# A change to a kernel

A Trainium2 kernel in raw Bass. Each change is traced through the code before it is run; then its result is given, and at the end why.

## The inputs

From the reference program:

~~~python
kernel_name = 'mk_seq_postln_d2_jaxref_r4_781a82'
~~~

The reference program's inputs, by name, type and shape:

~~~text
L0_attn_x: float32 [8, 512, 256]
L0_attn_in_proj_w: float32 [1024, 256]
L0_attn_conv_w: float32 [512, 1, 4]
L0_attn_conv_b: float32 [512]
L0_attn_x_proj_w: float32 [257, 512]
L0_attn_dt_proj_w: float32 [512, 1]
L0_attn_dt_proj_b: float32 [512]
L0_attn_A_log: float32 [1, 128]
L0_attn_norm_w: float32 [512]
L0_attn_out_proj_w: float32 [256, 512]
L0_ffn_w1_w: float32 [1024, 256]
L0_ffn_w1_s: float32 [1024]
L0_ffn_w2_w: float32 [1024, 256]
L0_ffn_w2_s: float32 [1024]
L0_ffn_h1_w: float32 [1024, 1024]
L0_ffn_h1_s: float32 [1024]
L0_ffn_h2_w: float32 [1024, 1024]
L0_ffn_h2_s: float32 [1024]
L0_ffn_w3_w: float32 [256, 1024]
L0_ffn_w3_s: float32 [256]
L1_attn_w_qkv: float32 [768, 256]
L1_attn_w_swiglu: float32 [512, 256]
L1_attn_w_out: float32 [256, 256]
L1_ffn_gate_w: float32 [256, 8]
L1_ffn_fc_w: float32 [8, 256, 1024]
L1_ffn_proj_w: float32 [8, 1024, 256]
~~~

## The kernel

This version passes the check below. Parts that the changes do not touch are left out, as marked.

~~~python
from contextlib import ExitStack
import concourse.bass as bass
from concourse import mybir
import numpy as np
F32 = mybir.dt.float32
BF16 = mybir.dt.bfloat16
U32 = mybir.dt.uint32
ALU = mybir.AluOpType
ACT = mybir.ActivationFunctionType
AX = mybir.AxisListType.X
P = 128
BATCH, SEQ, DIM = 8, 512, 256
INNER = 512
STATE = 128
TAPS = 4
HID = 1024
EXPERTS = 8
TT = SEQ // P
KD = DIM // P
KI = INNER // P
KH = HID // P
PARTS = 3
BLK = 32
BANK = 512
NORMS = 3
TILES = BATCH * TT
JOBS = 2 * BATCH + EXPERTS
RUN = JOBS - 1
LN_EPS = 1e-5
RMS_EPS = 1.1920929e-07
FIRST = 1
def hold(eng, passed):
    eng.sem_inc(passed, 1)
def project_phase(nc, bank, d, used):
    with ExitStack() as ctx:
        def sb(name, shape, dt=F32):
            return ctx.enter_context(nc.sbuf_tensor(name, shape, dt))
        counts = []
        def dma_sem(name):
            used.append(nc.alloc_semaphore(name))
            return used[-1]
        def sem(name):
            counts.append(dma_sem(name))
            return counts[-1]
        wx = sb("p_wx", [P, KD, INNER])
        wbc = sb("p_wbc", [P, KI, 2 * STATE + 1])
        cw = sb("p_cw", [P, KI, TAPS])
        cb = sb("p_cb", [P, KI])
        dtw = sb("p_dtw", [P, INNER])
        dtb = sb("p_dtb", [P, INNER])
        ident = sb("p_ident", [P, P])
        xT = sb("p_xT", [P, KD, SEQ])
        xpad = sb("p_xpad", [P, KI, SEQ + TAPS - 1])
        conv = sb("p_conv", [P, KI, SEQ])
        xc = sb("p_xc", [P, KI, SEQ])
        bc = sb("p_bc", [P, 2, SEQ])
        r = sb("p_r", [P, TT])
        pre = sb("p_pre", [P, TT, INNER])
        mag = sb("p_mag", [P, TT, INNER])
        one = sb("p_one", [P, TT, INNER])
        lnw = sb("p_lnw", [P, TT, INNER])
        val = sb("p_val", [P, 2, TT, INNER])
        rest = sb("p_rest", [P, 2, TT, INNER])
        part = sb("p_part", [P, 2, PARTS, TT, INNER], BF16)
        w_in = dma_sem("p_w_in")
        x_in = dma_sem("p_x_in")
        pad0 = sem("p_pad0")
        xi_ps = sem("p_xi_ps")
        xi_cp = sem("p_xi_cp")
        tap = sem("p_tap")
        xc_ok = sem("p_xc_ok")
        bc_ps = sem("p_bc_ps")
        bc_cp = sem("p_bc_cp")
        bc_free = sem("p_bc_free")
        part_free = sem("p_part_free")
        bc_out = dma_sem("p_bc_out")
        r_ps = sem("p_r_ps")
        r_cp = sem("p_r_cp")
        u_ps = sem("p_u_ps")
        pre_ok = sem("p_pre_ok")
        abs_ok = sem("p_abs_ok")
        exp_ok = sem("p_exp_ok")
        one_ok = sem("p_one_ok")
        ln_ok = sem("p_ln_ok")
        err_ok = sem("p_err_ok")
        log_ok = sem("p_log_ok")
        val_ok = sem("p_val_ok")
        hi_ok = sem("p_hi_ok")
        rest_ok = sem("p_rest_ok")
        mid_ok = sem("p_mid_ok")
        lo_ok = sem("p_lo_ok")
        part_out = dma_sem("p_part_out")
        U0 = 4
        block = ctx.enter_context(nc.Block())
        @block.sync
        def _(sp):
            for q in counts:
                sp.sem_inc(q, FIRST)
            for dst, src in ((wx, "wxT"), (cw, "conv_w"), (cb, "conv_b"), (wbc, "wbcT"),
                             (dtw, "dt_w"), (dtb, "dt_b"), (ident, "ident")):
                sp.dma_start(dst[:], d[src]).then_inc(w_in, 16)
            with sp.Fori(0, BATCH) as s:
                for c in range(2):
                    sp.wait_ge(bc_cp, FIRST + s * 2 + c + 1)
                    sp.dma_start(d["BC"][s * 2 + c], bc[:, c]).then_inc(bc_out, 16)
                sp.wait_ge(bc_out, 16 * 2 * (s + 1))
                sp.sem_inc(bc_free, 1)
                for v in range(2):
                    for c, ok in enumerate((hi_ok, mid_ok, lo_ok)):
                        sp.wait_ge(ok, FIRST + s * 2 + v + 1)
                        hold(sp, pad0)
                        sp.dma_start(d["STEP_SEQ"][v, c, s], part[:, v, c]).then_inc(part_out, 16)
                sp.wait_ge(part_out, 16 * 2 * PARTS * (s + 1))
                sp.sem_inc(part_free, 1)
        @block.gpsimd
        def _(pool):
            pool.dma_start(xT[:], d["xT"][0]).then_inc(x_in, 16)
            def cut(s):
                for v in range(2):
                    pool.wait_ge(mid_ok, FIRST + (s - 1) * 2 + v + 1)
                    pool.wait_ge(hi_ok, FIRST + s * 2 + v + 1)
                    pool.tensor_tensor(rest[:, v], val[:, v], part[:, v, 0], ALU.subtract).then_inc(rest_ok, 1)
                for v in range(2):
                    pool.wait_ge(mid_ok, FIRST + s * 2 + v + 1)
                    pool.wait_ge(rest_ok, FIRST + s * 2 + v + 1)
                    pool.tensor_tensor(part[:, v, 2], rest[:, v], part[:, v, 1], ALU.subtract).then_inc(lo_ok, 1)
            def load(s):
                pool.wait_ge(xi_ps, FIRST + s * KI)
                pool.dma_start(xT[:], d["xT"][s]).then_inc(x_in, 16)
            load(1)
            with pool.Fori(1, BATCH - 1) as s:
                load(s + 1)
                cut(s - 1)
            cut(BATCH - 2)
            cut(BATCH - 1)
        @block.tensor
        def _(pe):
            pe.wait_ge(w_in, 16 * 7)
            def inner(s):
                pe.wait_ge(x_in, 16 * (s + 1))
                pe.wait_ge(xi_cp, FIRST + s * KI)
                for e in range(KI):
                    for k in range(KD):
                        mm = pe.matmul(bank[:, e], wx[:, k, e * P:(e + 1) * P], xT[:, k],
                                       start=(k == 0), stop=(k == KD - 1))
                    mm.then_inc(xi_ps, 1)
            def products(s):
                pe.wait_ge(val_ok, FIRST + s * 2)
                pe.wait_ge(xc_ok, FIRST + (s + 1) * KI)
                for i in range(TT):
                    for k in range(KI):
                        mm = pe.matmul(bank[:, U0 + 2, i:i + 1], xc[:, k, i * P:(i + 1) * P], wbc[:, k, 0:1],
                                       start=(k == 0), stop=(k == KI - 1))
                mm.then_inc(r_ps, 1)
                for c in range(2):
                    for k in range(KI):
                        mm = pe.matmul(bank[:, U0 + c], wbc[:, k, 1 + c * STATE:1 + (c + 1) * STATE],
                                       xc[:, k], start=(k == 0), stop=(k == KI - 1))
                    mm.then_inc(bc_ps, 1)
                for i in (3, 2, 0, 1):
                    if i < 2:
                        pe.wait_ge(bc_cp, FIRST + s * 2 + i + 1)
                    if i == 2:
                        pe.wait_ge(r_cp, FIRST + s + 1)
                    for k in range(KI):
                        mm = pe.transpose(bank[:, U0 + i, k * P:(k + 1) * P], xc[:, k, i * P:(i + 1) * P],
                                          ident[:])
                mm.then_inc(u_ps, 1)
            inner(0)
            with pe.Fori(0, BATCH - 1) as s:
                inner(s + 1)
                products(s)
            products(BATCH - 1)
        @block.scalar
        def _(act):
            def inner(s):
                act.wait_ge(pad0, FIRST + 1)
                act.wait_ge(tap, FIRST + s * KI * TAPS)
                for e in range(KI):
                    act.wait_ge(xi_ps, FIRST + s * KI + e + 1)
                    act.activation(xpad[:, e, TAPS - 1:], bank[:, e], ACT.Copy).then_inc(xi_cp, 1)
            def silu(s):
                act.wait_ge(u_ps, FIRST + s)
                for e in range(KI):
                    act.wait_ge(tap, FIRST + (s * KI + e + 1) * TAPS)
                    act.activation(xc[:, e], conv[:, e], ACT.Silu).then_inc(xc_ok, 1)
            def b_and_c(s):
                act.wait_ge(bc_free, FIRST + s)
                for c in range(2):
                    act.wait_ge(bc_ps, FIRST + s * 2 + c + 1)
                    act.activation(bc[:, c], bank[:, U0 + c], ACT.Copy).then_inc(bc_cp, 1)
            def softplus(s):
                act.wait_ge(pre_ok, FIRST + (s + 1) * TT)
                act.wait_ge(log_ok, FIRST + s)
                act.activation(mag[:], pre[:], ACT.Abs).then_inc(abs_ok, 1)
                act.wait_ge(abs_ok, FIRST + s + 1)
                act.activation(mag[:], mag[:], ACT.Exp, scale=-1.0).then_inc(exp_ok, 1)
                act.wait_ge(one_ok, FIRST + s + 1)
                act.activation(lnw[:], one[:], ACT.Ln).then_inc(ln_ok, 1)
            def first_parts(s):
                act.wait_ge(part_free, FIRST + s)
                for v in range(2):
                    act.wait_ge(val_ok, FIRST + s * 2 + v + 1)
                    act.activation(part[:, v, 0], val[:, v], ACT.Copy).then_inc(hi_ok, 1)
            def second_parts(s):
                for v in range(2):
                    act.wait_ge(rest_ok, FIRST + s * 2 + v + 1)
                    act.activation(part[:, v, 1], rest[:, v], ACT.Copy).then_inc(mid_ok, 1)
            inner(0)
            silu(0)
            b_and_c(0)
            with act.Fori(1, BATCH) as s:
                inner(s)
                softplus(s - 1)
                silu(s)
                first_parts(s - 1)
                b_and_c(s)
                second_parts(s - 1)
            softplus(BATCH - 1)
            first_parts(BATCH - 1)
            second_parts(BATCH - 1)
        @block.vector
        def _(dve):
            dve.memset(xpad[:, :, 0:TAPS - 1], 0.0).then_inc(pad0, 1)
            dve.wait_ge(w_in, 16 * 7)
            dve.wait_ge(pad0, FIRST + 1)
            def taps(s, e):
                if e == 0:
                    dve.wait_ge(xc_ok, FIRST + s * KI)
                dve.wait_ge(xi_cp, FIRST + s * KI + e + 1)
                for t in range(TAPS):
                    if t == 0:
                        dve.tensor_scalar(conv[:, e], xpad[:, e, 0:SEQ], cw[:, e, 0:1], cb[:, e:e + 1],
                                          ALU.mult, ALU.add).then_inc(tap, 1)
                    else:
                        dve.wait_ge(tap, FIRST + (s * KI + e) * TAPS + t)
                        dve.scalar_tensor_tensor(out=conv[:, e], in0=xpad[:, e, t:t + SEQ],
                                                 scalar=cw[:, e, t:t + 1], in1=conv[:, e],
                                                 op0=ALU.mult, op1=ALU.add).then_inc(tap, 1)
            def column(s):
                dve.wait_ge(r_ps, FIRST + s + 1)
                dve.tensor_copy(r[:, :], bank[:, U0 + 2, 0:TT]).then_inc(r_cp, 1)
            def argument(s):
                dve.wait_ge(r_cp, FIRST + s + 1)
                for i in range(TT):
                    dve.scalar_tensor_tensor(out=pre[:, i], in0=dtw[:], scalar=r[:, i:i + 1], in1=dtb[:],
                                             op0=ALU.mult, op1=ALU.add).then_inc(pre_ok, 1)
            def one_more(s):
                dve.wait_ge(exp_ok, FIRST + s + 1)
                dve.wait_ge(err_ok, FIRST + s)
                dve.tensor_scalar(one[:], mag[:], 1.0, None, ALU.add).then_inc(one_ok, 1)
            def lost(s):
                dve.wait_ge(one_ok, FIRST + s + 1)
                dve.wait_ge(ln_ok, FIRST + s + 1)
                dve.scalar_tensor_tensor(out=mag[:], in0=one[:], scalar=-1.0, in1=mag[:],
                                         op0=ALU.add, op1=ALU.subtract).then_inc(err_ok, 1)
            def steps(s):
                dve.wait_ge(err_ok, FIRST + s + 1)
                dve.tensor_tensor(lnw[:], lnw[:], mag[:], ALU.subtract).then_inc(log_ok, 1)
                dve.wait_ge(log_ok, FIRST + s + 1)
                dve.wait_ge(rest_ok, FIRST + s * 2)
                dve.scalar_tensor_tensor(out=val[:, 0], in0=pre[:], scalar=0.0, in1=lnw[:],
                                         op0=ALU.max, op1=ALU.add).then_inc(val_ok, 1)
                dve.wait_ge(val_ok, FIRST + s * 2 + 1)
                dve.wait_ge(u_ps, FIRST + s + 1)
                dve.tensor_tensor(val[:, 1], val[:, 0], bank[:, U0:], ALU.mult).then_inc(val_ok, 1)
            for e in range(KI):
                taps(0, e)
            column(0)
            argument(0)
            with dve.Fori(1, BATCH) as s:
                taps(s, 0)
                taps(s, 1)
                one_more(s - 1)
                taps(s, 2)
                taps(s, 3)
                lost(s - 1)
                steps(s - 1)
                column(s)
                argument(s)
            one_more(BATCH - 1)
            lost(BATCH - 1)
            steps(BATCH - 1)
LANES = 4
TEAMS = BATCH // LANES
GROUP = 4
CHUNKS = BLK // GROUP
UNITS = LANES * BLK
READS = LANES * CHUNKS
HALVES = 2
TURNS = SEQ // (HALVES * BLK)
POOL_COLS = 352
DT_BANKS, V_BANKS, Y_BANKS = 2, 4, LANES // 2
A_SLOTS = 8
H_SLOTS = 2 * LANES * GROUP
CREDIT = HALVES * UNITS
AHEAD = 2
STORES = Y_BANKS * GROUP
COPY_AT = (12, 19)
STORE_AT = tuple(range(24, 24 + 12 * STORES, 12))
def scan_phase(nc, bank, d, used):
    with ExitStack() as ctx:
        def sb(name, shape, dt=F32):
            return ctx.enter_context(nc.sbuf_tensor(name, shape, dt))
        def sem(name):
            used.append(nc.alloc_semaphore(name))
            return used[-1]
        pick = sb("s_pick", [P, BLK, P], BF16)
        a_log = sb("s_a_log", [P, 1])
        a_neg = sb("s_a_neg", [P, 2])
        step = sb("s_step", [P, HALVES, LANES, 2, INNER], BF16)
        bcol = sb("s_bcol", [P, HALVES, LANES, BLK])
        ccol = sb("s_ccol", [P, HALVES, LANES, BLK])
        cdiag = sb("s_cdiag", [P, HALVES, LANES, GROUP, CHUNKS, 32])
        decay = sb("s_decay", [P, A_SLOTS, INNER])
        kept = sb("s_kept", [P, LANES, INNER])
        h = sb("s_h", [P, H_SLOTS, INNER])
        y = sb("s_y", [P, Y_BANKS, INNER])
        w_in = sem("s_w_in")
        zeroed = sem("s_zeroed")
        a_ok = sem("s_a_ok")
        in_blk = [sem(f"s_in_blk{k}") for k in range(HALVES)]
        diag_ok = sem("s_diag_ok")
        dt_ps = sem("s_dt_ps")
        v_ps = sem("s_v_ps")
        decay_ok = sem("s_decay_ok")
        pool_kept = sem("s_pool_kept")
        dve_kept = sem("s_dve_kept")
        h_ok = sem("s_h_ok")
        h_zero = sem("s_h_zero")
        read_ok = sem("s_read_ok")
        y_cp = sem("s_y_cp")
        y_out = sem("s_y_out")
        filled = sem("s_filled")
        passed = sem("s_passed")
        sp_passed = sem("s_sp_passed")
        block = ctx.enter_context(nc.Block())
        DT0, V0, Y0 = 0, DT_BANKS, DT_BANKS + V_BANKS
        IN_ONE = LANES * (2 * PARTS + 2) * 16
        def turns(team, it):
            return team * TURNS + it
        @block.sync
        def _(sp):
            sp.dma_start(pick[:], d["pick"]).then_inc(w_in, 16)
            sp.dma_start(a_log[:], d["A_log"]).then_inc(w_in, 16)
            with sp.Fori(0, TEAMS) as team:
                with sp.Fori(0, TURNS) as it:
                    n = turns(team, it)
                    for k in range(HALVES):
                        sp.wait_ge(h_ok, n * (HALVES * UNITS) + CREDIT + (k + 1 - HALVES) * UNITS)
                        hold(sp, sp_passed)
                        sp.wait_ge(diag_ok, n * (HALVES * LANES) + CREDIT + (k + 1 - HALVES) * LANES)
                        hold(sp, sp_passed)
                        for b in range(LANES):
                            s = team * LANES + b
                            for v in range(2):
                                for c in range(PARTS):
                                    sp.dma_start(step[c * BLK:(c + 1) * BLK, k, b, v],
                                                 d["STEP_BLK"][v, c, s * (SEQ // BLK) + it * HALVES + k]
                                                 ).then_inc(in_blk[k], 16)
                            for c, dst in ((0, bcol), (1, ccol)):
                                sp.dma_start(dst[:, k, b],
                                             d["BC"][s * 2 + c, :, bass.ds((it * HALVES + k) * BLK, BLK)]
                                             ).then_inc(in_blk[k], 16)
        @block.tensor
        def _(pe):
            pe.sem_inc(read_ok, CREDIT - LANES)
            pe.wait_ge(w_in, 32)
            pe.wait_ge(zeroed, 3)
            for j in range(Y_BANKS):
                for q in range(GROUP):
                    pe.matmul(bank[q * 32:(q + 1) * 32, Y0 + j], cdiag[:, 0, 0, q, 0], h[:, 0],
                              start=True, stop=False)
            def read_out(n, g, b):
                k, c = g // CHUNKS % HALVES, g % CHUNKS
                pe.wait_ge(h_ok, n * (HALVES * UNITS) + CREDIT + (g + 1) * GROUP * LANES - LANES + b + 1)
                if c == 0:
                    pe.wait_ge(diag_ok, (n * HALVES + k) * LANES + CREDIT + b + 1)
                if c == 0 and b % 2 == 0:
                    pe.wait_ge(y_cp, (n * HALVES + k) * Y_BANKS + CREDIT + b // 2 + 1)
                for q in range(GROUP):
                    slot = ((g * GROUP + q) * LANES + b) % H_SLOTS
                    mm = pe.matmul(bank[q * 32:(q + 1) * 32, Y0 + b // 2], cdiag[:, k, b, q, c],
                                   h[:, slot], start=(c == 0 and b % 2 == 0),
                                   stop=(c == CHUNKS - 1 and b % 2 == 1))
                mm.then_inc(read_ok, 1)
            with pe.Fori(0, TEAMS) as team:
                with pe.Fori(0, TURNS) as it:
                    n = turns(team, it)
                    u0 = n * (HALVES * UNITS)
                    def broadcast_dt(u):
                        k, t, b = u // UNITS, u % UNITS // LANES, u % LANES
                        if u % UNITS == 0:
                            pe.wait_ge(in_blk[k], (n + 1) * IN_ONE)
                        pe.wait_ge(decay_ok, u0 + CREDIT + u + 1 - DT_BANKS)
                        pe.matmul(bank[:, DT0 + u % DT_BANKS], pick[:, t], step[:, k, b, 0],
                                  start=True, stop=True).then_inc(dt_ps, 1)
                    for u in range(AHEAD):
                        broadcast_dt(u)
                    for u in range(HALVES * UNITS):
                        k, t, b = u // UNITS, u % UNITS // LANES, u % LANES
                        if u + AHEAD < HALVES * UNITS:
                            broadcast_dt(u + AHEAD)
                        pe.wait_ge(h_ok, u0 + CREDIT + u + 1 - V_BANKS)
                        pe.matmul(bank[:, V0 + u % V_BANKS], pick[:, t], step[:, k, b, 1],
                                  start=True, stop=True).then_inc(v_ps, 1)
                        if b == LANES - 1:
                            g = k * CHUNKS + t // GROUP
                            if g:
                                read_out(n, g - 1, t % GROUP)
                            elif t == 0:
                                for q in range(LANES):
                                    read_out(n, -1, q)
            for b in range(LANES):
                read_out(TEAMS * TURNS, -1, b)
        @block.scalar
        def _(act):
            act.sem_inc(decay_ok, CREDIT)
            act.sem_inc(y_cp, CREDIT)
            act.dma_start(a_neg[:, 0:1], d["A_log"]).then_inc(y_out, 16)
            act.wait_ge(y_out, 16)
            act.wait_ge(w_in, 32)
            act.activation(a_neg[:, 0:1], a_log[:], ACT.Exp).then_inc(a_ok, 1)
            act.wait_ge(a_ok, 1)
            act.activation(a_neg[:, 1:2], a_neg[:, 0:1], ACT.Copy, scale=-1.0).then_inc(a_ok, 1)
            act.wait_ge(a_ok, 2)
            def y_copy(m, j):
                act.wait_ge(read_ok, m * READS + CREDIT - (LANES - 2 * j - 2))
                act.wait_ge(y_out, m * (STORES * 16) + 16)
                act.activation(y[:, j], bank[:, Y0 + j], ACT.Copy).then_inc(y_cp, 1)
            def y_store(m, i):
                j, q = i // GROUP, i % GROUP
                act.wait_ge(y_cp, m * Y_BANKS + CREDIT + j + 1)
                act.dma_start(d["Y_BLK"][m, j, q], y[q * 32:q * 32 + 2 * CHUNKS, j]).then_inc(y_out, 16)
            with act.Fori(0, TEAMS) as team:
                with act.Fori(0, TURNS) as it:
                    n = turns(team, it)
                    u0 = n * (HALVES * UNITS)
                    for u in range(HALVES * UNITS):
                        act.wait_ge(dt_ps, u0 + u + 1)
                        act.wait_ge(pool_kept, u0 + CREDIT + u + 1 - A_SLOTS)
                        act.wait_ge(dve_kept, u0 + CREDIT + u + 1 - A_SLOTS)
                        act.activation(decay[:, u % A_SLOTS], bank[:, DT0 + u % DT_BANKS], ACT.Exp,
                                       scale=a_neg[:, 1:2]).then_inc(decay_ok, 1)
                        k, late = u // UNITS, u % UNITS
                        if late in COPY_AT:
                            y_copy(n * HALVES + k, COPY_AT.index(late))
                        if late in STORE_AT:
                            y_store(n * HALVES + k, STORE_AT.index(late))
            last = TEAMS * TURNS * HALVES
            for j in range(Y_BANKS):
                y_copy(last, j)
            for i in range(STORES):
                y_store(last, i)
            act.wait_ge(y_out, 16 + (last + 1) * STORES * 16)
        def kept_waits(eng, team, u0, u):
            eng.wait_ge(decay_ok, u0 + CREDIT + u + 1)
            eng.wait_ge(h_ok, u0 + CREDIT + u + 1 - LANES)
            if u < LANES:
                eng.wait_ge(h_zero, (team + 1) * LANES)
        @block.gpsimd
        def _(pool):
            pool.memset(step[PARTS * BLK:], 0.0).then_inc(zeroed, 1)
            for i in range(JOBS * SEQ // (BATCH * SEQ)):
                pool.dma_start(d["SLOTS_FILL"][i], d["x_rows"]).then_inc(filled, 16)
            pool.sem_inc(pool_kept, CREDIT)
            pool.sem_inc(diag_ok, CREDIT)
            with pool.Fori(0, TEAMS) as team:
                with pool.Fori(0, TURNS) as it:
                    n = turns(team, it)
                    u0 = n * (HALVES * UNITS)
                    def diagonals(k):
                        pool.wait_ge(in_blk[k], (n + 1) * IN_ONE)
                        pool.wait_ge(zeroed, 3)
                        pool.wait_ge(read_ok, (n * HALVES + k + 1 - HALVES) * READS + CREDIT)
                        for b in range(LANES):
                            flat = cdiag[:, k, b].rearrange("p q c m -> p q (c m)")
                            first = b % 2 * CHUNKS
                            hold(pool, passed)
                            pool.tensor_copy(flat[:, :, first:first + 33 * (CHUNKS - 1) + 1:33],
                                             ccol[:, k, b].rearrange("p (c q) -> p q c", q=GROUP)
                                             ).then_inc(diag_ok, 1)
                    for u in range(HALVES * UNITS):
                        if u % UNITS == LANES:
                            diagonals(u // UNITS)
                        kept_waits(pool, team, u0, u)
                        pool.tensor_tensor(kept[:, u % LANES, 0:POOL_COLS], decay[:, u % A_SLOTS, 0:POOL_COLS],
                                           h[:, (u - LANES) % H_SLOTS, 0:POOL_COLS], ALU.mult).then_inc(pool_kept, 1)
            pool.wait_ge(filled, 16 * (JOBS * SEQ // (BATCH * SEQ)))
        @block.vector
        def _(dve):
            dve.memset(cdiag[:], 0.0).then_inc(zeroed, 1)
            dve.memset(h[:], 0.0).then_inc(zeroed, 1)
            dve.sem_inc(dve_kept, CREDIT)
            dve.sem_inc(h_ok, CREDIT)
            with dve.Fori(0, TEAMS) as team:
                dve.wait_ge(read_ok, team * (TURNS * HALVES * READS) + CREDIT)
                for b in range(LANES):
                    dve.memset(h[:, H_SLOTS - LANES + b], 0.0).then_inc(h_zero, 1)
                with dve.Fori(0, TURNS) as it:
                    n = turns(team, it)
                    u0 = n * (HALVES * UNITS)
                    def keep(u):
                        kept_waits(dve, team, u0, u)
                        dve.tensor_tensor(kept[:, u % LANES, POOL_COLS:], decay[:, u % A_SLOTS, POOL_COLS:],
                                          h[:, (u - LANES) % H_SLOTS, POOL_COLS:], ALU.mult).then_inc(dve_kept, 1)
                    keep(0)
                    for u in range(HALVES * UNITS):
                        k, t, b = u // UNITS, u % UNITS // LANES, u % LANES
                        if u + 1 < HALVES * UNITS:
                            keep(u + 1)
                        dve.wait_ge(pool_kept, u0 + CREDIT + u + 1)
                        dve.wait_ge(dve_kept, u0 + CREDIT + u + 1)
                        dve.wait_ge(v_ps, u0 + u + 1)
                        if u % (GROUP * LANES) == b:
                            dve.wait_ge(read_ok, n * (HALVES * READS) + CREDIT
                                        + (u // (GROUP * LANES) - 2) * LANES + b + 1)
                        if u % UNITS == 0:
                            dve.wait_ge(in_blk[k], (n + 1) * IN_ONE)
                        dve.scalar_tensor_tensor(out=h[:, u % H_SLOTS], in0=bank[:, V0 + u % V_BANKS],
                                                 scalar=bcol[:, k, b, t:t + 1], in1=kept[:, b],
                                                 op0=ALU.mult, op1=ALU.add).then_inc(h_ok, 1)
def mix_phase(nc, bank, d):
    with ExitStack() as ctx:
        def sb(name, shape, dt=F32):
            return ctx.enter_context(nc.sbuf_tensor(name, shape, dt))
        def sem(name):
            return ctx.enter_context(nc.semaphore(name))
        names = {"wz": [P, KD, INNER], "wo": [P, KI, DIM], "w1": [P, KD, HID], "w2": [P, KD, HID],
                 "h1": [P, KH, HID], "h2": [P, KH, HID], "w3": [P, KH, DIM], "qkv": [P, KD, 3 * DIM],
                 "swi": [P, KD, 2 * DIM], "wout": [P, KD, DIM],
                 "s1": [P, KH], "s2": [P, KH], "sh1": [P, KH], "sh2": [P, KH], "s3": [P, DIM],
                 "norm_w": [P, INNER], "ident": [P, P]}
        w = {k: sb("m_" + k, shape) for k, shape in names.items()}
        xT = sb("m_xT", [P, KD, SEQ])
        xa = sb("m_xa", [P, TT, DIM])
        xn1 = sb("m_xn1", [P, TT, DIM])
        res = sb("m_res", [P, TT, DIM])
        x2 = sb("m_x2", [P, TT, DIM])
        xn2 = sb("m_xn2", [P, TT, DIM])
        cT1 = sb("m_cT1", [P, KD, SEQ])
        cT2 = sb("m_cT2", [P, KD, SEQ])
        ma = sb("m_ma", [P, KH, SEQ])
        mb = sb("m_mb", [P, KH, SEQ])
        side = sb("m_side", [P, 3 * KI, SEQ])
        st = sb("m_st", [P, NORMS, TT, 6])
        mv = sb("m_mv", [P, NORMS, TT, 2])
        rstd = sb("m_rstd", [P, NORMS, TT])
        sm = sb("m_sm", [P, 48])
        const = sb("m_const", [P, 2])
        eps_ln, eps_rms = const[:, 0:1], const[:, 1:2]
# ... lines 552 to 555 left out
        DMA_SEMS = "y_in x_in xT_in out_dma".split()
        COUNTS = """const_ok z_ps z_ok sq rs_ln rs_ok g1 g_ok gT_ps gT_ok o_ps xt_ps xt_a xt_v res_ok
# ... lines 558 to 560 left out
        PER_NORM = "pre st_ok mv_ok ln_l ln_ok lnx".split()
        sems = {n: sem("m_" + n) for n in DMA_SEMS + COUNTS + [n + str(m) for n in PER_NORM for m in range(NORMS)]}
        def S(name, m=""):
            return sems[name + str(m)]
        WEIGHTS = {"gate": ("wz", "norm_w", "ident", "wo"), "mlp_in": ("w1", "w2", "s1", "s2"),
                   "mlp_1": ("h1", "sh1"), "mlp_2": ("h2", "sh2", "w3", "s3"), "attn": ("qkv", "swi", "wout")}
        w_in = {stage: sem("m_w_" + stage) for stage in WEIGHTS}
        def weights_in(eng, stage):
            eng.wait_ge(w_in[stage], 16 * len(WEIGHTS[stage]))
        def gated(s):
            return BATCH if isinstance(s, int) and s == BATCH - 1 else s + 2
        @block.sync
        def _(sp):
            for name, q in sems.items():
                if name not in DMA_SEMS:
                    sp.sem_inc(q, FIRST)
            def load(s):
                sp.wait_ge(S("o_ps"), FIRST + s * TT)
                if s >= 2:
                    sp.wait_ge(S("at_ps"), FIRST + (s - 1) * TT)
                for k in range(P // BLK):
                    sp.dma_start(yt[k * BLK:(k + 1) * BLK], d["Y_SEQ"][s // LANES, s % LANES, k]
                                 ).then_inc(S("y_in"), 16)
                sp.wait_ge(S("lnx", 0), FIRST + s * TT)
                sp.dma_start(xa[:], d["x_tiles"][s]).then_inc(S("x_in"), 16)
            def store(s):
                sp.wait_ge(S("lnx", 2), FIRST + (s + 1) * TT)
                sp.dma_start(d["MIXED"][s], xn2[:]).then_inc(S("out_dma"), 16)
                sp.wait_ge(S("out_dma"), 16 * (s + 1))
                sp.sem_inc(S("out_ok"), 1)
            for k in WEIGHTS["gate"]:
                sp.dma_start(w[k][:], d[k]).then_inc(w_in["gate"], 16)
            load(0)
            load(1)
            for s in range(BATCH):
                if s + 2 < BATCH:
                    load(s + 2)
                store(s)
        @block.gpsimd
        def _(pool):
            pool.memset(eps_ln, LN_EPS).then_inc(S("const_ok"), 1)
            pool.memset(eps_rms, RMS_EPS).then_inc(S("const_ok"), 1)
            pool.dma_start(xT[:], d["xT"][0]).then_inc(S("xT_in"), 16)
            for stage in list(WEIGHTS)[1:]:
                for k in WEIGHTS[stage]:
                    pool.dma_start(w[k][:], d[k]).then_inc(w_in[stage], 16)
            def keep(s):
                pool.wait_ge(S("lnx", 0), FIRST + (s + 1) * TT)
                pool.wait_ge(S("pre", 1), FIRST + s * TT)
                hold(pool, S("passed"))
                pool.tensor_copy(res[:], xn1[:]).then_inc(S("res_ok"), 1)
            with pool.Fori(0, BATCH - 1) as s:
                pool.wait_ge(S("z_ps"), FIRST + (s + 1) * TT)
                pool.dma_start(xT[:], d["xT"][s + 1]).then_inc(S("xT_in"), 16)
                keep(s)
            keep(BATCH - 1)
        @block.tensor
        def _(pe):
            def product(dst, lhs, rhs, n):
                for k in range(n):
                    mm = pe.matmul(dst, lhs(k), rhs(k), start=(k == 0), stop=(k == n - 1))
                return mm
            def half(first, i):
                return bank[:, first + i // 2, i % 2 * DIM:(i % 2 + 1) * DIM]
            def turn(src, ready, s, first):
                for i in range(TT):
                    pe.wait_ge(ready, FIRST + s * TT + i + 1)
                    for k in range(KD):
                        mm = pe.transpose(bank[:, first + k, i * P:(i + 1) * P],
                                          src[:, i, k * P:(k + 1) * P], w["ident"][:])
                return mm
            def z(s, attended):
# ... lines 633 to 650 left out
            def project(s):
                pe.wait_ge(S("gT_ok"), FIRST + (s + 1) * TT)
                for i in range(TT):
                    product(half(S0, i), lambda k: gT[:, k, i * P:(i + 1) * P], lambda k: w["wo"][:, k], KI
                            ).then_inc(S("o_ps"), 1)
            def turn_normed(s):
                turn(xn1, S("lnx", 0), s, S0 + 2).then_inc(S("xt_ps"), 1)
# ... lines 658 to 687 left out
            def mlp_out(s):
                pe.wait_ge(S("h2_ok"), FIRST + (s + 1) * KH)
                for i in range(TT):
                    product(half(0, i), lambda k: ma[:, k, i * P:(i + 1) * P], lambda k: w["w3"][:, k], KH
                            ).then_inc(S("w3_ps"), 1)
            def turn_attended(s):
                pe.wait_ge(S("pre", 0), FIRST + gated(s) * TT)
                turn(xn2, S("xr_ok"), s, S0).then_inc(S("xnT_ps"), 1)
# ... lines 696 to 704 left out
            def turn_qk(first, ps):
                for c in range(KD):
                    for i in range(TT):
                        mm = pe.transpose(bank[:, S0 + c, i * P:(i + 1) * P],
                                          qk[:, i, (first + c) * P:(first + c + 1) * P], w["ident"][:])
                    mm.then_inc(ps, 1)
# ... lines 711 to 717 left out
            def q_turned(s):
                pe.wait_ge(S("ew_ok"), FIRST + (s + 1) * KD)
                turn_qk(0, S("qT_ps"))
            def swiglu(s):
                pe.wait_ge(S("yc_ok"), FIRST + (s + 1) * KD)
                for f in (2, 3, 0, 1):
                    product(bank[:, S0 + f], lambda k: w["swi"][:, k, f * P:(f + 1) * P], lambda k: u[:, 6 + k], KD
                            ).then_inc(S("uv_ps"), 1)
            def attended(s):
                pe.wait_ge(S("hh_ok"), FIRST + (s + 1) * KD)
                for i in range(TT):
                    product(half(S0, i), lambda k: u[:, 4 + k, i * P:(i + 1) * P],
                            lambda k: w["wout"][:, k], KD).then_inc(S("at_ps"), 1)
# ... lines 731 to 765 left out
            body(BATCH - 1, True, False)
            for step in (turn_attended, q_and_k, k_and_v, q_turned, swiglu, attended):
                step(BATCH - 1)
        @block.scalar
        def _(act):
            act.wait_ge(S("const_ok"), FIRST + 2)
            def inverse_root(dst, src, scale, eps, ln_sem, ok_sem, n):
                act.activation(dst, src, ACT.Ln, bias=eps, scale=scale).then_inc(ln_sem, 1)
                act.wait_ge(ln_sem, FIRST + n + 1)
                act.activation(dst, dst, ACT.Exp, scale=-0.5).then_inc(ok_sem, 1)
            def norm(s, m):
                act.wait_ge(S("mv_ok", m), FIRST + (s + 1) * TT)
                inverse_root(rstd[:, m], mv[:, m, :, 1], 1.0, eps_ln, S("ln_l", m), S("ln_ok", m), s)
            def mean_square(s):
                act.wait_ge(S("y_in"), 16 * (P // BLK) * (s + 1))
                for i in range(TT):
                    act.activation(gT[:, i], yt[:, i], ACT.Square, accum_out=sm[:, i:i + 1]).then_inc(S("sq"), 1)
                act.wait_ge(S("sq"), FIRST + (s + 1) * TT)
                inverse_root(sm[:, 4:8], sm[:, 0:4], 1.0 / INNER, eps_rms, S("rs_ln"), S("rs_ok"), s)
            def silu_z(s):
                for i in range(TT):
                    act.wait_ge(S("z_ps"), FIRST + s * TT + i + 1)
                    act.activation(sz[:, i], bank[:, S0 + i], ACT.Silu).then_inc(S("z_ok"), 1)
            def gated_out(s):
                for i in range(TT):
                    act.wait_ge(S("gT_ps"), FIRST + s * TT + i + 1)
                    act.activation(gT[:, :, i * P:(i + 1) * P],
                                   bank[:, S0 + i].rearrange("p (k t) -> p k t", k=KI), ACT.Copy
                                   ).then_inc(S("gT_ok"), 1)
            def normed_out(s):
                act.wait_ge(S("xt_ps"), FIRST + s + 1)
                act.activation(cT1[:, 0], bank[:, S0 + 2], ACT.Copy).then_inc(S("xt_a"), 1)
            def silu(s, j):
                if j == 0:
                    weights_in(act, "mlp_in")
                act.wait_ge(S("gate_ps"), FIRST + s * KH + j + 1)
                act.activation(mb[:, j], bank[:, j % 2], ACT.Silu, scale=w["s1"][:, j:j + 1]
                               ).then_inc(S("silu_ok"), 1)
            def gelu_1(s, j):
                if j == 0:
                    weights_in(act, "mlp_1")
                act.wait_ge(S("h1_ps"), FIRST + s * KH + j + 1)
                act.activation(mb[:, j], bank[:, j % 4], ACT.Gelu, scale=w["sh1"][:, j:j + 1]
                               ).then_inc(S("h1_ok"), 1)
            def gelu_2(s, j):
                if j == 0:
                    weights_in(act, "mlp_2")
                act.wait_ge(S("h2_ps"), FIRST + s * KH + j + 1)
                act.activation(ma[:, j], bank[:, j % 4], ACT.Gelu, scale=w["sh2"][:, j:j + 1]
                               ).then_inc(S("h2_ok"), 1)
# ... lines 816 to 823 left out
            def attended_out(s):
                act.wait_ge(S("xnT_ps"), FIRST + s + 1)
                act.activation(cT2[:, 0], bank[:, S0], ACT.Copy).then_inc(S("xnT_a"), 1)
# ... lines 827 to 835 left out
            def exp_k(s):
                for c in range(KD):
                    act.wait_ge(S("kT_ps"), FIRST + s * KD + c + 1)
                    act.activation(u[:, c], bank[:, S0 + c], ACT.Exp).then_inc(S("ew_ok"), 1)
            def exp_q(s):
                for c in range(KD):
                    act.wait_ge(S("qT_ps"), FIRST + s * KD + c + 1)
                    act.activation(u[:, 2 + c], bank[:, S0 + c], ACT.Exp, scale=-1.0).then_inc(S("eq_ok"), 1)
            def silu_g(s):
                for c in range(KD):
                    act.wait_ge(S("uv_ps"), FIRST + s * 2 * KD + c + 1)
                    act.activation(u[:, c], bank[:, S0 + 2 + c], ACT.Silu).then_inc(S("sg_ok"), 1)
# ... lines 848 to 888 left out
            norm(BATCH - 1, 1)
            for step in (mean_square_x, attended_out, mean_square_qk, exp_k, exp_q, silu_g):
                step(BATCH - 1)
            norm(BATCH - 1, 2)
        @block.vector
        def _(dve):
            def statistics(s, m, src):
                for i in range(TT):
                    dve.wait_ge(S("pre", m), FIRST + s * TT + i + 1)
                    dve.bn_stats(st[:, m, i], src[:, i]).then_inc(S("st_ok", m), 1)
                for i in range(TT):
                    dve.wait_ge(S("st_ok", m), FIRST + s * TT + i + 1)
                    hold(dve, S("passed"))
                    dve.bn_aggr(mv[:, m, i], st[:, m, i]).then_inc(S("mv_ok", m), 1)
            def normed(s, m, src, dst):
                dve.wait_ge(S("mv_ok", m), FIRST + (s + 1) * TT)
                dve.wait_ge(S("ln_ok", m), FIRST + s + 1)
                for i in range(TT):
                    dve.tensor_scalar(dst[:, i], src[:, i], mv[:, m, i, 0:1], rstd[:, m, i:i + 1],
                                      ALU.subtract, ALU.mult).then_inc(S("lnx", m), 1)
            def gate(s):
# ... lines 910 to 927 left out
            def normed_out(s):
                dve.wait_ge(S("xt_ps"), FIRST + s + 1)
                dve.tensor_copy(cT1[:, 1], bank[:, S0 + 3]).then_inc(S("xt_v"), 1)
# ... lines 931 to 956 left out
            def attended_out(s):
                dve.wait_ge(S("xnT_ps"), FIRST + s + 1)
                dve.tensor_copy(cT2[:, 1], bank[:, S0 + 1]).then_inc(S("xnT_v"), 1)
# ... lines 960 to 998 left out
            def swiglu(s):
                for c in range(KD):
                    dve.wait_ge(S("sg_ok"), FIRST + s * KD + c + 1)
                    dve.wait_ge(S("uv_ps"), FIRST + s * 2 * KD + KD + c + 1)
                    dve.tensor_tensor(u[:, 4 + c], bank[:, S0 + c], u[:, c], ALU.mult).then_inc(S("hh_ok"), 1)
# ... lines 1004 to 1041 left out
            normed(last, 1, x2, x2)
            for step in (to_unit, attended_out, unit_qk, attend, swiglu, add_attended):
                step(last)
LEAD = 4
def expert_phase(nc, bank, d, out):
    with ExitStack() as ctx:
        def sb(name, shape, dt=F32):
            return ctx.enter_context(nc.sbuf_tensor(name, shape, dt))
        def sem(name):
            return ctx.enter_context(nc.semaphore(name))
# ... lines 1052 to 1080 left out
        eps = sb("e_eps", [P, 1])
        w_in = sem("e_w_in")
        x_in = [sem(f"e_x_in{s}") for s in range(BATCH)]
        turn_ps, turn_a, turn_v, lg_ps = sem("e_turn_ps"), sem("e_turn_a"), sem("e_turn_v"), sem("e_lg_ps")
# ... lines 1085 to 1101 left out
        NW = len(names)
# ... lines 1103 to 1105 left out
        def _(sp):
            for k in names:
                sp.dma_start(w[k][:], d[k]).then_inc(w_in, 16)
            for s in range(BATCH):
                sp.dma_start(x[:, s * TT:(s + 1) * TT], d["MIXED"][s]).then_inc(x_in[s], 16)
            sp.sem_inc(made_free, LEAD)
            sp.dma_start(made[:, 0, 0, 0:1], d["pcol"]).then_inc(made_out, 16)
            sp.wait_ge(scattered, 16 * 2 * TILES)
            for j in range(2):
                sp.dma_start(xs[:, j], d["SLOT_TILES"][j]).then_inc(xs_in[j], 16)
            def store(j, slot_):
                sp.wait_ge(made_ok, LEAD + 2 * (j + 1))
                hold(sp, sp_passed)
                sp.wait_ge(made_out, 16 * (j + 1))
                sp.sem_inc(made_free, 1)
                sp.dma_start(d["EXPERT_OUT_TILES"][j], made[:, slot_]).then_inc(made_out, 16)
            with sp.Fori(0, (RUN - 1) // 2) as it:
                for r in range(2):
                    j = it * 2 + r
                    sp.wait_ge(T_ps, LEAD + j + 1)
                    hold(sp, sp_passed)
                    sp.dma_start(xs[:, r], d["SLOT_TILES"][j + 2]).then_inc(xs_in[r], 16)
                    store(j, r)
            store(RUN - 1, (RUN - 1) % 2)
            sp.wait_ge(made_out, 16 * (RUN + 1))
            sp.sem_inc(all_out, 1)
            for s in range(BATCH):
                sp.wait_ge(y_ok, (s + 1) * TT)
                sp.dma_start(out[s], got[:, 0, s * TT:(s + 1) * TT]).then_inc(out_dma, 16)
            sp.wait_ge(out_dma, 16 * BATCH)
        @block.gpsimd
        def _(pool):
            pool.memset(eps[:], LN_EPS).then_inc(eps_ok, 1)
            def fetch(j):
                if j >= 2:
                    pool.wait_ge(up_ps, LEAD + (j - 1) * KH)
                pool.indirect_dma_start(fc[:, j % 2], None, d["FC_ROWS"],
                                        bass.IndirectOffsetOnAxis(ap=rows[:, j:j + 1], axis=0)).then_inc(fc_in[j % 2], 16)
                if j >= 2:
                    pool.wait_ge(down_ps, LEAD + (j - 1) * 2)
                pool.indirect_dma_start(pj[:, j % 2], None, d["PJ_ROWS"],
                                        bass.IndirectOffsetOnAxis(ap=rows[:, j:j + 1], axis=0)).then_inc(pj_in[j % 2], 16)
            pool.wait_ge(rows_ok, 1)
            for j in range(2):
                fetch(j)
            for s in range(BATCH):
                pool.wait_ge(x_in[s], 16)
            pool.wait_ge(slot_ok, 1)
            for c in range(TILES):
                for k in range(2):
                    pool.indirect_dma_start(d["SLOTS"], bass.IndirectOffsetOnAxis(ap=slot[:, k, c:c + 1], axis=0),
                                            x[:, c], None).then_inc(scattered, 16)
            for j in range(2, RUN):
                fetch(j)
            pool.wait_ge(all_out, 1)
            for c in range(TILES):
                for k in range(2):
                    pool.indirect_dma_start(got[:, k, c], None, d["EXPERT_OUT"],
                                            bass.IndirectOffsetOnAxis(ap=slot[:, k, c:c + 1], axis=0)
                                            ).then_inc(got_in[c // TT], 16)
        @block.tensor
        def _(pe):
            for q in (T_ps, up_ps, down_ps):
                pe.sem_inc(q, LEAD)
            def product(dst, lhs, rhs, n):
                for k in range(n):
                    mm = pe.matmul(dst, lhs(k), rhs(k), start=(k == 0), stop=(k == n - 1))
                return mm
            def logits(s):
# ... lines 1175 to 1180 left out
                mm.then_inc(lg_ps, 1)
            pe.wait_ge(w_in, 16 * NW)
            for s in range(BATCH):
                pe.wait_ge(x_in[s], 16)
# ... lines 1185 to 1240 left out
        def _(act):
            for q in (T_a, up_ok):
                act.sem_inc(q, LEAD)
            for s in range(BATCH):
                act.wait_ge(turn_ps, s + 1)
                if s >= 2:
                    act.wait_ge(lg_ps, s - 1)
                act.activation(cT[:, s % 2, 0], bank[:, s % 2 * KD], ACT.Copy).then_inc(turn_a, 1)
            act.wait_ge(shifted, 1)
            act.activation(ex[:], ex[:], ACT.Exp).then_inc(ex_ok, 1)
            act.wait_ge(lg_ps, BATCH)
            def turned(j):
                act.wait_ge(T_ps, LEAD + j + 1)
                act.activation(cT[:, 0, 0], bank[:, T0], ACT.Copy).then_inc(T_a, 1)
            def gelu(j, r):
                act.wait_ge(down_ps, LEAD + 2 * (j - 1))
                for m in range(KH):
                    act.wait_ge(up_ps, LEAD + j * KH + m + 1)
                    act.activation(hid[:, r, m], bank[:, m % 4], ACT.Gelu).then_inc(up_ok, 1)
            turned(0)
            gelu(0, 0)
            turned(1)
            with act.Fori(0, (RUN - 1) // 2) as it:
                for r in range(2):
                    gelu(it * 2 + 1 + r, (r + 1) % 2)
                    turned(it * 2 + 2 + r)
            act.wait_ge(eps_ok, 1)
            for s in range(BATCH):
                tiles = slice(s * TT, (s + 1) * TT)
                act.wait_ge(mv_ok, (s + 1) * TT)
                act.activation(rstd[:, tiles], mv[:, tiles, 1], ACT.Ln, bias=eps[:, 0:1]).then_inc(ln_l, 1)
                act.wait_ge(ln_l, s + 1)
                act.activation(rstd[:, tiles], rstd[:, tiles], ACT.Exp, scale=-0.5).then_inc(ln_ok, 1)
        @block.vector
        def _(dve):
# ... lines 1276 to 1298 left out
            dve.wait_ge(atf_ok, 1)
            dve.wait_ge(w_in, 16 * NW)
            lane = w["lane"][:].rearrange("p (c e) -> p c e", e=EXPERTS)
            for k in range(2):
# ... lines 1303 to 1356 left out
            def turned(j):
                dve.wait_ge(T_ps, LEAD + j + 1)
                dve.tensor_copy(cT[:, 0, 1], bank[:, T0 + 1]).then_inc(T_v, 1)
# ... lines 1360 to 1395 left out
def block_kernel(nc, d, out):
    with ExitStack() as ctx:
        bank = ctx.enter_context(nc.psum_tensor("bank", [P, 8, BANK], F32))
        step = nc.dram_tensor("step_parts", (2 * PARTS * BATCH * SEQ, INNER), BF16, kind="Internal").ap()
        bcm = nc.dram_tensor("b_and_c", (BATCH * 2 * STATE, SEQ), F32, kind="Internal").ap()
        y = nc.dram_tensor("y_scan", (LANES * BLK + BATCH * SEQ, INNER), F32, kind="Internal").ap()
        d = dict(d)
        d["STEP_BLK"] = step.rearrange("(v c n p) d -> v c n p d", v=2, c=PARTS, p=BLK)
        d["STEP_SEQ"] = step.rearrange("(v c s i p) d -> v c s p i d", v=2, c=PARTS, i=TT, p=P)
        d["BC"] = bcm.rearrange("(n p) t -> n p t", p=P)
        d["Y_BLK"] = y.rearrange("(m j r q) d -> m j q r d", j=Y_BANKS, r=2 * CHUNKS, q=GROUP)
        d["Y_SEQ"] = y[LANES * BLK:].rearrange("(g i k b r) d -> g b k r i d", g=TEAMS, k=P // BLK,
                                               b=LANES, r=BLK)
        mixed = nc.dram_tensor("mixed", (BATCH, P, TT, DIM), F32, kind="Internal").ap()
        slots = nc.dram_tensor("slots", (JOBS * SEQ, DIM), F32, kind="Internal").ap()
        outs = nc.dram_tensor("expert_out", (RUN * SEQ, DIM), F32, kind="Internal").ap()
# ... lines 1412 to 1426 left out
def kernel(**inputs):
# ... lines 1428 to 1430 left out
    def tall(a):
        return a.reshape(a.shape[0] // P, P, -1).transpose(1, 0, 2)
    def row(a):
        return np.broadcast_to(a.reshape(1, -1), (P, a.size))
    def col(a):
        return a.reshape(-1, P).T
    x = g["L0_attn_x"]
    w_in = g["L0_attn_in_proj_w"]
    xp = g["L0_attn_x_proj_w"]
    pick = np.zeros((P, BLK, P), np.float32)
    for c in range(PARTS):
        for t in range(BLK):
            pick[c * BLK + t, t] = 1.0
    arrays = {
        "xT": x.transpose(0, 2, 1).reshape(BATCH, KD, P, SEQ).transpose(0, 2, 1, 3),
        "x_tiles": x.reshape(BATCH, TT, P, DIM).transpose(0, 2, 1, 3),
        "wxT": tall(w_in[:INNER].T), "wz": tall(w_in[INNER:].T), "wbcT": tall(xp.T),
        "conv_w": tall(g["L0_attn_conv_w"][:, 0]), "conv_b": col(g["L0_attn_conv_b"]),
        "dt_w": row(g["L0_attn_dt_proj_w"]), "dt_b": row(g["L0_attn_dt_proj_b"]),
# ... lines 1450 to 1459 left out
        "lane": row(np.tile(np.arange(EXPERTS, dtype=np.float32), TILES)),
        "before": np.triu(np.ones((P, P), np.float32), 1), "ones": np.ones((P, P), np.float32),
        "fresh": row(np.tile((np.arange(TILES) > 0).astype(np.float32), EXPERTS)),
# ... lines 1463 to 1467 left out
    for k, a in arrays.items():
        a = np.ascontiguousarray(a)
        feed[f"in_{k}"] = a
        d[k] = nc.dram_tensor(f"in_{k}", a.shape, mybir.dt.from_np(a.dtype), kind="ExternalInput").ap()
    out = nc.dram_tensor("out", (BATCH, P, TT, DIM), F32, kind="ExternalOutput").ap()
# ... lines 1473 to 1476 left out
~~~

## The check

Each version is built for the chip and then run in the instruction-level simulator with its race detector on. The run must end, and the outputs must be finite and agree with the reference within bounds. A version can fail by a data race, a semaphore race, a deadlock, NaN or inf, wrong values, a read of memory that it has not written, or a refusal by the build. The simulator fills memory that was never written with NaN and refuses most reads of bytes that still belong to an earlier tile.

## Change 1, to the kernel above

~~~diff
--- before.py
+++ after.py
@@ -62,6 +62,7 @@
         val = sb("p_val", [P, 2, TT, INNER])
         rest = sb("p_rest", [P, 2, TT, INNER])
         part = sb("p_part", [P, 2, PARTS, TT, INNER], BF16)
+        wx_in = dma_sem("p_wx_in")
         w_in = dma_sem("p_w_in")
         x_in = dma_sem("p_x_in")
         pad0 = sem("p_pad0")
@@ -98,7 +99,7 @@
                 sp.sem_inc(q, FIRST)
             for dst, src in ((wx, "wxT"), (cw, "conv_w"), (cb, "conv_b"), (wbc, "wbcT"),
                              (dtw, "dt_w"), (dtb, "dt_b"), (ident, "ident")):
-                sp.dma_start(dst[:], d[src]).then_inc(w_in, 16)
+                sp.dma_start(dst[:], d[src]).then_inc(wx_in if src == "wxT" else w_in, 16)
             with sp.Fori(0, BATCH) as s:
                 for c in range(2):
                     sp.wait_ge(bc_cp, FIRST + s * 2 + c + 1)
@@ -135,7 +136,7 @@
             cut(BATCH - 1)
         @block.tensor
         def _(pe):
-            pe.wait_ge(w_in, 16 * 7)
+            pe.wait_ge(wx_in, 16)
             def inner(s):
                 pe.wait_ge(x_in, 16 * (s + 1))
                 pe.wait_ge(xi_cp, FIRST + s * KI)
@@ -167,6 +168,7 @@
                                           ident[:])
                 mm.then_inc(u_ps, 1)
             inner(0)
+            pe.wait_ge(w_in, 16 * 6)
             with pe.Fori(0, BATCH - 1) as s:
                 inner(s + 1)
                 products(s)
@@ -222,7 +224,7 @@
         @block.vector
         def _(dve):
             dve.memset(xpad[:, :, 0:TAPS - 1], 0.0).then_inc(pad0, 1)
-            dve.wait_ge(w_in, 16 * 7)
+            dve.wait_ge(w_in, 16 * 6)
             dve.wait_ge(pad0, FIRST + 1)
             def taps(s, e):
                 if e == 0:
@@ -369,7 +371,7 @@
             pe.wait_ge(zeroed, 3)
             for j in range(Y_BANKS):
                 for q in range(GROUP):
-                    pe.matmul(bank[q * 32:(q + 1) * 32, Y0 + j], cdiag[:, 0, 0, q, 0], h[:, 0],
+                    pe.matmul(bank[q * 32:(q + 1) * 32, Y0 + j], cdiag[:, 0, 0, q, 0], h[:, H_SLOTS - 1],
                               start=True, stop=False)
             def read_out(n, g, b):
                 k, c = g // CHUNKS % HALVES, g % CHUNKS
@@ -461,6 +463,8 @@
         @block.gpsimd
         def _(pool):
             pool.memset(step[PARTS * BLK:], 0.0).then_inc(zeroed, 1)
+            pool.wait_ge(zeroed, 1)
+            pool.memset(cdiag[:], 0.0).then_inc(zeroed, 1)
             for i in range(JOBS * SEQ // (BATCH * SEQ)):
                 pool.dma_start(d["SLOTS_FILL"][i], d["x_rows"]).then_inc(filled, 16)
             pool.sem_inc(pool_kept, CREDIT)
@@ -489,8 +493,7 @@
             pool.wait_ge(filled, 16 * (JOBS * SEQ // (BATCH * SEQ)))
         @block.vector
         def _(dve):
-            dve.memset(cdiag[:], 0.0).then_inc(zeroed, 1)
-            dve.memset(h[:], 0.0).then_inc(zeroed, 1)
+            dve.memset(h[:, H_SLOTS - LANES * GROUP:], 0.0).then_inc(zeroed, 1)
             dve.sem_inc(dve_kept, CREDIT)
             dve.sem_inc(h_ok, CREDIT)
             with dve.Fori(0, TEAMS) as team:
~~~

### Trace

1. The hunks in order.
 - New DMA semaphore `wx_in` ("p_wx_in") in the project phase.
 - The `wxT` load now increments `wx_in`; the other six loads increment `w_in`.
 - TensorE's first wait becomes `pe.wait_ge(wx_in, 16)`.
 - `pe.wait_ge(w_in, 16 * 6)` is added after `inner(0)`.
 - VectorE's wait becomes `w_in >= 96`.
 - Scan phase: the opening matmuls read `h[:, H_SLOTS - 1]` in place of `h[:, 0]`.
 - GpSimd gains `pool.wait_ge(zeroed, 1)` and a memset of `cdiag` incrementing `zeroed`.
 - VectorE loses the `cdiag` memset, and its `h` memset covers only `h[:, H_SLOTS - LANES * GROUP:]`.

2. `wx_in` and `w_in` counts. The load tuple has seven entries: wx, cw, cb, wbc, dtw, dtb, ident. One goes to `wx_in` (final value 16), six go to `w_in` (final value 96). Both waits ask for the full total, so no partial DMA completion can satisfy them. `wx_in` comes from `dma_sem`, not `sem`, so `for q in counts: sp.sem_inc(q, FIRST)` does not add 1 to it. The counts agree.

3. Does any TensorE read in `inner(0)` touch a tensor outside `wx`? Its matmuls are `pe.matmul(bank[:, e], wx[:, k, ...], xT[:, k], ...)`. `wx` is covered by `wx_in >= 16`, `xT` by `x_in >= 16`. `products` reads `wbc` and `ident`. It first runs inside the Fori, after `pe.wait_ge(w_in, 16 * 6)`. TensorE is covered.

4. VectorE in the project phase reads `cw` and `cb` in `taps`, and `dtw` and `dtb` in `argument`. All four are among the six loads. It never reads `wx`. ScalarE reads `xpad`, `conv`, `pre` and PSUM, no weight. An earlier start of `inner(0)` can let ScalarE write `xpad[:, e, 3:]` before the other weights land. That region is disjoint from the columns 0 to 2 that VectorE clears, and `act.wait_ge(pad0, FIRST + 1)` still stands. Nothing is uncovered there.

5. Could the new wait after `inner(0)` hang? SP issues the seven loads before its Fori and waits for nothing first. All complete, so `w_in` reaches 96. No cycle.

6. `h` slots. `H_SLOTS = 2 * 4 * 4 = 32` and `LANES * GROUP = 16`, so the memset covers slots 16 to 31. The opening matmuls read slot 31, which is inside. For `read_out(0, -1, b)` the slot is `((-4 + q) * 4 + b) % 32`: q=0, b=0 gives 16; q=3, b=3 gives 31. All are cleared.

7. Is any slot 0 to 15 read before it is written? `kept` at u=0..3 reads `(u - 4) % 32` = 28..31. At u=4 it reads slot 0 after `h_ok >= CREDIT + 1`, which is unit 0's write. `read_out(0, 0, b)` reads slots b, 4+b, 8+b, 12+b. Its wait is `CREDIT + 16 - 4 + b + 1`; for b=3 this is CREDIT + 16, unit 15 written. A middle trip, g=3, reads slots 48..63 mod 32 = 16..31, written by units 48..63. The last, `read_out(TEAMS * TURNS, -1, b)`, again reads 16..31 from the final group. No NaN enters from the uncleared half.

8. VectorE's team-0 memsets of slots 28..31 come after `dve.wait_ge(read_ok, CREDIT)`. `read_ok` starts at CREDIT - 4, so all four `read_out(0, -1, q)` must finish. Those follow TensorE's `pe.wait_ge(zeroed, 3)` and the opening matmuls. The new read of slot 31 is therefore finished before slot 31 is written again. Matmuls complete in program order, as the Trainium skill's TensorE page on the clock gate and matmul states, so the increment also covers the opening ones.
 Does TensorE reach those read-outs without VectorE? Units 0 to 3 need `h_ok >= CREDIT + u - 3`, at most CREDIT, which `dve.sem_inc(h_ok, CREDIT)` gives beforehand. It does.

9. `cdiag` on GpSimd. It is SBUF, so the engine can write it; the contents are contiguous fp32. Readers and writers: TensorE waits for `zeroed >= 3`; `diagonals` waits for `zeroed >= 3` before its `tensor_copy` into `cdiag`. Increments in total: pool step 1, pool `cdiag` 1, VectorE `h` 1, making 3. The waits for 3 need every one, so `cdiag`, `h` and `step` are all cleared at that point. Data ordering holds.

10. Now the added `pool.wait_ge(zeroed, 1)`. Which increment meets it? The increments of `zeroed` that can precede it:
 - `pool.memset(step[PARTS * BLK:], 0.0).then_inc(zeroed, 1)` on GpSimd,
 - `dve.memset(h[:, H_SLOTS - LANES * GROUP:], 0.0).then_inc(zeroed, 1)` on VectorE.
 Is anything between the two? VectorE's memset is the first instruction of its block with no wait before it. GpSimd's is the first of its own. Neither engine waits on the other before incrementing.
 So value 1 may mean the step memset finished, or the `h` memset finished while the step memset is still running. Completion on GpSimd is signalled by its semaphore, so being earlier on the queue does not fix that the step increment is the one seen.

11. Does any ordering make the VectorE increment always later than this wait? It would need a VectorE wait on something after the GpSimd wait. VectorE's first wait, `read_ok`, comes after its increment. So the increment is concurrent with the wait, and the wait can be met by either. At value 1 it is a partial count over two unordered producers. The former code waited on `zeroed` only for 3, the full total, where the mixture is harmless.

12. Is the ambiguity harmful to data? `step` rows 96..127 and `cdiag` are disjoint, and every later reader needs 3. The values would be right. The rule of the check, however, names a semaphore race separately from a data race: a wait that different increments can meet.
 Comparison with other mixed semaphores: `pad0 >= FIRST + 1` = 2 needs both SP's initial increment and VectorE's memset; SP's later `hold(sp, pad0)` follows `hi_ok`, which depends on ScalarE and VectorE work after their `pad0` waits. There the extra increments are ordered after the waits. The new wait has no such ordering.

13. Remaining items. Adding one semaphore is small growth; the mix phase's semaphore list is partly left out, so the total cannot be formed. No SBUF is added. DRAM use is unchanged.

14. Weighing. Data paths for `wx`, `w_in`, `h` and `cdiag` close on their waits. The single open point is `pool.wait_ge(zeroed, 1)`, concurrent with VectorE's increment of the same semaphore on every run, since no schedule orders them. The forecast is a semaphore race reported at the start of the scan phase.

Verdict before the run: it fails with a semaphore race (chance of passing: 8 in 100).

### Result

The version failed with a semaphore race.

~~~text
SemaphoreRace: Pool (I-5355) waits for semaphore $101 s_zeroed >= 1, which can be met by Pool (I-5353) (incremented it to 1) and also by DVE (I-6718) (incremented it to 2): on hardware the wait may pass after either.
~~~

## Trying a fix

Steps 10 and 11 found this fault: `s_zeroed >= 1` on Pool can be met by Pool I-5353, the `step` memset, or by DVE I-6718, the `h` memset. The two memsets on Pool share no bytes, so the repair drops the needless wait; the waits for 3 stay.

~~~diff
--- before.py
+++ after.py
@@ -464,5 +464,4 @@
         def _(pool):
             pool.memset(step[PARTS * BLK:], 0.0).then_inc(zeroed, 1)
-            pool.wait_ge(zeroed, 1)
             pool.memset(cdiag[:], 0.0).then_inc(zeroed, 1)
             for i in range(JOBS * SEQ // (BATCH * SEQ)):
~~~

Every remaining wait on `zeroed` asks for 3, which is all its increments: two from GpSimd and one from VectorE. `step` and `cdiag` are separate tensors, so their memsets may overlap. `diagonals` still waits for 3 before it writes `cdiag`, and TensorE before it reads. The remaining risk is a fault in the weight split or the uncleared half of `h` that the first report hid; the printed waits show none. Chance of passing: 93 in 100.

The patched version failed with a data race.

~~~text
RaceCondition: Serialization hazard (Pool instruction with Q7 core 0 writing SBUF partitions 96-111 then Pool instruction with Q7 core 6 writing SBUF partitions 96-111): the earlier instruction is Pool instruction #51 and engine Pool is only synchronized with Pool instructions through #50 when the current instruction issues; two Q7 cores both reading, or both writing, the same 16 SBUF partitions at the same time can corrupt data and hang the Pool engine (seen on trn2 hardware). Make the Pool engine wait for the earlier instruction's completion before it issues the current one.
Earlier instruction:
I-5353 :  PL Memset out=[dt.bfloat16@s_step_set+786432:[[8192, 32], [1, 8192]]] mode=Const constant=0  update:S[s_zeroed]++1
Current instruction:
I-5354 :  PL Memset out=[dt.float32@s_cdiag_set:[[8192, 128], [1, 8192]]] mode=Const constant=0  update:S[s_zeroed]++1
~~~

### A second try, on top of the first

The first fault is gone, but the first patch fell short: dropping the wait exposed a hazard that it had guarded. `step[PARTS * BLK:]` starts at partition 96, so Q7 core 0 writes partitions 96-111 for I-5353. `cdiag[:]` starts at partition 0, so core 6 writes 96-111 for I-5354. Pool is synchronized only through #50, while the earlier memset is #51. That the bytes are disjoint does not help, since the hazard is two cores on one group of partitions. With both memsets kept on Pool and starting at the partitions they do, a repair has to make Pool wait for that memset, by an explicit drain or through a count that nobody else can raise. `pool_kept` is raised by GpSimd alone, so the step memset can supply 1 of its opening CREDIT. `zeroed` then totals 2, and its printed waits must follow.

~~~diff
--- before.py
+++ after.py
@@ -369,5 +369,5 @@
             pe.sem_inc(read_ok, CREDIT - LANES)
             pe.wait_ge(w_in, 32)
-            pe.wait_ge(zeroed, 3)
+            pe.wait_ge(zeroed, 2)
             for j in range(Y_BANKS):
                 for q in range(GROUP):
@@ -463,9 +463,10 @@
         @block.gpsimd
         def _(pool):
-            pool.memset(step[PARTS * BLK:], 0.0).then_inc(zeroed, 1)
+            pool.memset(step[PARTS * BLK:], 0.0).then_inc(pool_kept, 1)
+            pool.wait_ge(pool_kept, 1)
             pool.memset(cdiag[:], 0.0).then_inc(zeroed, 1)
             for i in range(JOBS * SEQ // (BATCH * SEQ)):
                 pool.dma_start(d["SLOTS_FILL"][i], d["x_rows"]).then_inc(filled, 16)
-            pool.sem_inc(pool_kept, CREDIT)
+            pool.sem_inc(pool_kept, CREDIT - 1)
             pool.sem_inc(diag_ok, CREDIT)
             with pool.Fori(0, TEAMS) as team:
@@ -475,5 +476,5 @@
                     def diagonals(k):
                         pool.wait_ge(in_blk[k], (n + 1) * IN_ONE)
-                        pool.wait_ge(zeroed, 3)
+                        pool.wait_ge(zeroed, 2)
                         pool.wait_ge(read_ok, (n * HALVES + k + 1 - HALVES) * READS + CREDIT)
                         for b in range(LANES):
~~~

Only the step memset can raise `pool_kept` to 1, because the later increments stand behind the wait on the same engine. The opening total is still 1 + 255 = 256. `zeroed` reaches 2 only after the `cdiag` and `h` memsets, and the former issues after `step` is cleared, so TensorE's reads stay covered. No semaphore is added. The risks are the smallest ScalarE wait, 249, which still needs the bulk increment, and a fault hidden until now. Chance of passing: 88 in 100.

The patched version passed the check.

The run confirms that the counts close and that both reports are gone in the simulator; the patched version was not run on a chip. It cures the fault, keeps the wait that the change wanted and gives up no part or overlap of it. No run tested the weight split or the half-cleared `h` alone. The first try's "needless wait" and "may overlap" are false: the second message shows that Pool needed a wait there although the tensors are separate. The second try says that the dropped wait had guarded this hazard. It had done so only when the `step` memset's increment met it, not when VectorE's did. That try is also too strict in asking for a count that nobody else can raise. Before GpSimd's second memset, `zeroed >= 2` would count both the `step` and the `h` memset, and the third increment stands behind the wait.

## Why change 1 failed

A wait that different, unordered increments can meet fixes neither of them; the first message gives this rule. In the passing start kernel every wait on `zeroed` asked for the full total, so it did not matter which increment came first.

The second message gives the other rule: two Q7 cores may not both read, or both write, the same 16 SBUF partitions at the same time, whatever bytes they touch. Cores are counted from the operand's start partition, so memsets that start at partitions 96 and 0 disagree. Before the change VectorE cleared `cdiag`, and GpSimd's next compute instruction waited for `decay_ok`, which leads back through TensorE to the full count of `zeroed`.

On trn2 the failing version therefore has a real hazard. If VectorE's increment meets the wait, the `cdiag` memset may start beside the `step` memset, which, by the message, can corrupt data and hang the Pool engine. This version was not run on a chip.

The trace in hindsight. The forecast was right. Steps 10 and 11 decided it: they name the increments that can meet the wait and show that VectorE's first wait, on `read_ok`, comes after its own increment.
Step 4 has one false phrase: "ScalarE reads `xpad`". ScalarE only writes `xpad` there, from `bank[:, e]`; VectorE's `taps` reads it. Nothing rests on this.
Step 12 is wrong to conclude "The values would be right" from disjoint tensors: the second run shows that the two memsets need an order because of the Q7 cores. Its finding that the new wait lacks an ordering holds. Its sentence that the extra increments of `pad0` are "ordered after the waits" is false for ScalarE's `inner(s)` from s = 2 on: `first_parts(0)` can release SP's `hold(sp, pad0)` before that wait. Such a wait is safe because those increments are ordered after the two that it counts.
The patched version keeps the split of `wx_in` and `w_in`, the half-cleared `h` and the opening read of slot 31, and the simulator reports no fault in what steps 2 to 8 cover. Step 13 rightly left the semaphore total open because of left-out lines.

To carry over. When a wait for a partial count is added on a semaphore that several engines increment, list every increment that nothing orders after the wait or after the increments that the wait counts. Before such a wait is dropped as needless, compare the start partitions of the Pool instructions on its two sides: disjoint bytes do not keep two Q7 cores off the same 16 partitions.
